# A change to a kernel

A Trainium2 kernel in raw Bass. Each change is traced through the code before it is run; then its result is given, and at the end why.

## The inputs

From the reference program:

~~~python
kernel_name = 'mk_seq_postln_d4_jaxref_r4_6b13e6'
~~~

The reference program's inputs, by name, type and shape:

~~~text
L0_attn_x: float32 [2, 1024, 1024]
L0_attn_Wqk_w: float32 [256, 1024]
L0_attn_Wqk_b: float32 [256]
L0_attn_Wv_w: float32 [128, 1024]
L0_attn_Wv_b: float32 [128]
L0_attn_Wo_w: float32 [1024, 128]
L0_attn_Wo_b: float32 [1024]
L0_ffn_up: float32 [16, 64, 256]
L0_ffn_down: float32 [16, 256, 64]
L0_ffn_perm: int32 [1024]
L1_attn_conv_w: float32 [3, 1024, 768]
L1_attn_conv_b: float32 [768]
L1_attn_wq: float32 [256, 16, 64]
L1_attn_bq: float32 [16, 64]
L1_attn_wk: float32 [256, 16, 64]
L1_attn_bk: float32 [16, 64]
L1_attn_wv: float32 [256, 16, 64]
L1_attn_bv: float32 [16, 64]
L1_attn_wo: float32 [16, 64, 256]
L1_attn_bo: float32 [256]
L1_attn_proj_w: float32 [256, 1024]
L1_attn_proj_b: float32 [1024]
L1_ffn_weight: float32 [1024, 1024]
L1_ffn_bias: float32 [1024]
L1_ffn_gate_w: float32 [8, 1024]
L1_ffn_in_channel_scale: float32 [8, 1024]
L1_ffn_out_channel_scale: float32 [8, 1024]
L2_attn_in_proj_w: float32 [1024, 4096]
L2_attn_conv_w: float32 [2048, 4]
L2_attn_conv_b: float32 [2048]
L2_attn_x_proj_w: float32 [96, 2048]
L2_attn_dt_proj_w: float32 [2048, 64]
L2_attn_dt_bias: float32 [2048]
L2_attn_A_log: float32 [2048, 16]
L2_attn_D_param: float32 [2048]
L2_attn_out_proj_w: float32 [1024, 2048]
L2_attn_dt_ln_w: float32 [64]
L2_attn_B_ln_w: float32 [16]
L2_attn_C_ln_w: float32 [16]
L2_ffn_w_packed: int32 [1024, 512]
L2_ffn_w_scales: float32 [1024, 8]
L2_ffn_perm: int32 [1024]
L2_ffn_bias: float32 [1024]
L3_attn_Wqkv: float32 [1024, 768]
L3_attn_bqkv: float32 [768]
L3_attn_Wo: float32 [256, 1024]
L3_attn_bo: float32 [1024]
L3_ffn_base_W: float32 [1024, 1024]
L3_ffn_base_b: float32 [1024]
L3_ffn_router_W: float32 [15, 1024]
L3_ffn_router_b: float32 [15]
L3_ffn_A: float32 [8, 16, 1024]
L3_ffn_B: float32 [8, 1024, 16]
L3_ffn_expert_map: int32 [15]
~~~

## The kernel

This version passes the check below. Parts that the changes do not touch are left out, as marked.

~~~python
import numpy as np
import concourse.bass as bass
from concourse import mybir
from contextlib import ExitStack
F32 = mybir.dt.float32
F32R = mybir.dt.float32r
I32 = mybir.dt.int32
U32 = mybir.dt.uint32
ACT = mybir.ActivationFunctionType
ALU = mybir.AluOpType
AX = mybir.AxisListType
P = 128
D = 1024
KT = D // P
BATCH, SEQ = 2, 1024
T = BATCH * SEQ
NT = 512
CHUNKS = T // NT
PAD = 1
def cols(X, c, shift=0):
    per = SEQ // NT
    at = PAD + (c % per) * NT + shift
    return X[:, :, c // per, at:at + NT]
class Stage:
    used = []
    def __init__(self, nc, name):
        self.nc, self.name, self.ctx, self.sems = nc, name, ExitStack(), []
# ... lines 28 to 33 left out
    def sb(self, name, shape, dt=F32):
        return self.ctx.enter_context(self.nc.sbuf_tensor(f"{self.name}_{name}", shape, dt))
    def ps(self, name, shape):
        return self.ctx.enter_context(self.nc.psum_tensor(f"{self.name}_{name}", shape, F32))
    def sem(self, name):
        self.sems.append(self.nc.alloc_semaphore(f"{self.name}_{name}"))
        return self.sems[-1]
# ... lines 41 to 44 left out
class Chain:
    def __init__(self, eng, sem):
        self.eng, self.sem, self.n = eng, sem, 0
    def link(self, ins):
        self.n += 1
        ins.then_inc(self.sem, 1)
        self.eng.wait_ge(self.sem, self.n)
class LayerNorm:
# ... lines 53 to 59 stand in the diff
        self.halved = s.sem("ln_halved")
        self.summed = s.sem("ln_summed")
        self.mean = s.sem("ln_mean")
        self.centred = s.sem("ln_centred")
        self.squared = s.sem("ln_squared")
        self.sqsummed = s.sem("ln_sqsummed")
# ... lines 66 to 71 stand in the diff
        return [slice(q * w, (q + 1) * w) for q in range(n)]
# ... lines 73 to 88 stand in the diff
        g.tensor_tensor(a, z[:, 0:2], z[:, 2:4], ALU.add).then_inc(self.halved, 1)
        g.wait_ge(z_ok, i * KT + 8)
        g.tensor_tensor(b, z[:, 4:6], z[:, 6:8], ALU.add).then_inc(self.halved, 1)
        g.wait_ge(self.halved, 4 * i + 2)
        g.tensor_tensor(a, a, b, ALU.add).then_inc(self.summed, 1)
    def g_sqsums(self, g, i):
        sq = self.sq
        g.wait_ge(self.squared, self.PARTS * i + 1)
        g.tensor_tensor(sq[:, 0:2], sq[:, 0:2], sq[:, 2:4], ALU.add).then_inc(self.halved, 1)
        g.wait_ge(self.squared, self.PARTS * i + 2)
        g.tensor_tensor(sq[:, 4:6], sq[:, 4:6], sq[:, 6:8], ALU.add).then_inc(self.halved, 1)
        g.wait_ge(self.halved, 4 * i + 4)
        g.tensor_tensor(sq[:, 0:2], sq[:, 0:2], sq[:, 4:6], ALU.add).then_inc(self.sqsummed, 1)
    def t_mean(self, t, i):
# ... lines 103 to 105 left out
        t.matmul(self.stats[:, 0, :], self.K.mean_w[:, :], self.part[:, 0], start=True, stop=False)
        t.matmul(self.stats[:, 0, :], self.K.mean_w[:, :], self.part[:, 1], start=False, stop=True).then_inc(self.mean, 1)
    def t_var(self, t, i):
        t.wait_ge(self.sqsummed, i + 1)
        if i:
            t.wait_ge(self.done, i)
        t.matmul(self.stats[:, 1, :], self.K.mean_w[:, :], self.sq[:, 0], start=True, stop=False)
        t.matmul(self.stats[:, 1, :], self.K.mean_w[:, :], self.sq[:, 1], start=False, stop=True).then_inc(self.var, 1)
    def t_mean_tile(self, t, m, z_ok):
        i = CHUNKS - 1
# ... lines 116 to 122 stand in the diff
        i = CHUNKS - 1
        t.wait_ge(self.done, i)
        for q, ks in enumerate(self.parts(i)):
            t.wait_ge(self.squared, self.PARTS * i + q + 1)
            for k in range(ks.start, ks.stop):
                last = t.matmul(self.stats[:, 1, :], self.K.mean_w[:, :], self.sq[:, k], start=k == 0, stop=k == KT - 1)
        last.then_inc(self.var, 1)
    def a_square(self, a, i):
        if i:
# ... lines 132 to 138 stand in the diff
class Consts:
    def __init__(self, nc, ctx):
        sb = lambda n, s: ctx.enter_context(nc.sbuf_tensor(n, s, F32))
        self.X = sb("state", [P, KT, BATCH, PAD + SEQ + PAD])
        self.mean_w = sb("mean_w", [P, P])
        self.eps = sb("eps", [P, 1])
        self.eps6 = sb("eps6", [P, 1])
        self.ident = sb("ident", [P, P])
        self.one = sb("one", [P, 1])
        self.out_stored = ctx.enter_context(nc.semaphore("out_stored"))
        with nc.semaphore("const_set") as set_, nc.Block() as block:
            @block.vector
            def _(v):
                v.memset(self.mean_w[:, :], 1.0 / D)
# ... lines 153 to 155 left out
                for b in range(BATCH):
                    v.memset(self.X[:, :, b, 0:PAD], 0.0)
                    v.memset(self.X[:, :, b, PAD + SEQ:], 0.0)
            @block.gpsimd
            def _(g):
                g.memset(self.ident[:, :], 0.0).then_inc(set_, 1)
                g.wait_ge(set_, 1)
                g.affine_select(out=self.ident[:, :], in_=self.ident[:, :], compare_op=ALU.not_equal,
                                fill=1.0, base=0, pattern=[[-1, P]], channel_multiplier=1)
ACC = 4
class DenseLN:
    NZ = 2
    MEAN_AT, VAR_AT = 0, 3
    CENTRE_AT, SCALE_AT = 0, 4
    TILE_SUMS_AT = {5: (0, 1, 2), 6: (3, 4), 7: (5, 6)}
    def __init__(self, s, K, acc=ACC):
        self.s, self.K, self.ln, self.ACC = s, K, LayerNorm(s, K, self.NZ), acc
        self.acc = s.ps("acc", [P, acc, NT])
        self.acc_ready = s.sem("acc_ready")
        self.acc_free = s.sem("acc_free")
        self.v_order = s.sem("v_order")
    def t_before(self, t, i): pass
    def v_before(self, v, i): pass
    def a_before(self, a, i): pass
    def t_after(self, t, i, m): pass
    def v_after(self, v, i, m): pass
    def a_after(self, a, i): pass
    def t_start(self, t): pass
    def v_start(self, v): pass
    def a_start(self, a): pass
# ... lines 186 to 195 left out
    def tensor(self, t):
        self.t_start(t)
        for i in range(CHUNKS):
            self.t_before(t, i)
            for m in range(KT):
                n = i * KT + m
                if n >= self.ACC:
                    t.wait_ge(self.acc_free, n - self.ACC + 1)
                self.t_tile(t, i, m, self.acc[:, n % self.ACC, :]).then_inc(self.acc_ready, 1)
                self.t_stats(t, n)
                if i == CHUNKS - 1:
                    for k in self.TILE_SUMS_AT.get(m, ()):
                        self.ln.t_mean_tile(t, k, self.acc_free)
                self.t_after(t, i, m)
        for n in range(CHUNKS * KT, (CHUNKS + 1) * KT):
            self.t_stats(t, n)
        self.ln.t_mean_tile(t, KT - 1, self.acc_free)
        self.ln.t_var_last(t)
    def v_stats(self, v, n):
        i = self.due(n, self.CENTRE_AT)
        if i is not None:
            self.ln.v_centre(v, i)
        i = self.due(n, self.SCALE_AT)
        if i is not None:
            self.ln.v_scale(v, i, self.link, cols(self.K.X, i))
    def vector(self, v):
        self.link = Chain(v, self.v_order).link
        self.v_start(v)
        for i in range(CHUNKS):
            self.v_before(v, i)
# ... lines 226 to 234 stand in the diff
        for n in range(CHUNKS * KT, (CHUNKS + 1) * KT):
            self.v_stats(v, n)
        self.ln.v_centre(v, CHUNKS - 1)
        self.ln.v_scale(v, CHUNKS - 1, self.link, cols(self.K.X, CHUNKS - 1))
    def gpsimd(self, g): pass
    def run(self, nc):
        with nc.Block() as block:
# ... lines 242 to 245 left out
            def _(g):
                self.gpsimd(g)
                for i in range(CHUNKS - 1):
                    self.ln.g_sums(g, i, self.acc_free)
                    self.ln.g_sqsums(g, i)
# ... lines 251 to 259 left out
    def scalar(self, a):
        self.a_start(a)
        for i in range(CHUNKS):
            self.a_before(a, i)
            if i:
                self.ln.a_square(a, i - 1)
                self.ln.a_std(a, i - 1)
            self.a_after(a, i)
        self.ln.a_square(a, CHUNKS - 1)
        self.ln.a_std(a, CHUNKS - 1)
class ThinLN(DenseLN):
    NZ = 3
    MEAN_AT, VAR_AT = 3, 8
    CENTRE_AT, SCALE_AT = 3, 9
HEADS, HE = 8, 16
HD = HEADS * HE
# ... lines 276 to 280 left out
class L0Attn:
    def __init__(self, nc, K, w):
        self.nc, self.K, self.w = nc, K, w
    def project(self, s, o):
        nc, K, w = self.nc, self.K, self.w
        W = s.sb("W", [P, KT, 3 * HD])
# ... lines 287 to 289 left out
        acc = s.ps("acc", [P, 4, NT])
        vacc = s.ps("vacc", [P, 2, NT])
        idx_in, b_in = s.sem("idx_in"), s.sem("b_in")
        idx2_ok = s.sem("idx2_ok")
        w_in = [s.sem(f"w_in{k}") for k in range(KT)]
        x_in = [[s.sem(f"x_in{k}_{b_}") for b_ in range(BATCH)] for k in range(KT)]
        acc_ready, hi_ok, lo_ok = s.sem("acc_ready"), s.sem("hi_ok"), s.sem("lo_ok")
        v_ready, v_ok = s.sem("v_ready"), s.sem("v_ok")
        with nc.Block() as block:
            @block.sync
            def _(e):
                e.dma_start(idx[:, :], w["perm"]).then_inc(idx_in, 16)
                e.dma_start(b[:, :], w["qk_b"]).then_inc(b_in, 16)
# ... lines 303 to 314 left out
            def _(v):
                v.wait_ge(idx_in, 16)
                for b_ in range(BATCH):
                    v.tensor_scalar(idx2[:, :, b_], idx[:, :], float(BATCH), float(b_), ALU.mult, ALU.add).then_inc(idx2_ok, 1)
# ... lines 319 to 362 left out
    def attend(self, s, o):
        nc, K, w = self.nc, self.K, self.w
# ... lines 365 to 370 left out
        Kk = s.sb("K", [P, G, SEQ], F32R)
# ... lines 372 to 391 left out
        with nc.Block() as block:
# ... lines 393 to 473 left out
            def _(t):
                t.wait_ge(sel_ok, 2)
                for n, (b, g) in enumerate(steps):
                    for c in range(NST):
                        h = g * G + c // 2
                        at = b * SEQ + (c % 2) * NT
# ... lines 480 to 534 left out
class L0Out(ThinLN):
    def __init__(self, s, K, w, oT):
        super().__init__(s, K)
        self.w, self.oT = w, oT
        self.idx = s.sb("idx", [P, KT], I32)
        self.rows = s.sb("rows", [P, KT, GROUPS * P + 1])
        self.W = s.sb("W", [P, GROUPS, D])
        self.tp = s.ps("tp", [P, 2, NT])
        self.idx_in = s.sem("idx_in")
        self.rows_in = [s.sem(f"rows_in{k}") for k in range(KT)]
        self.turned = s.sem("turned")
        self.w_ok = s.sem("w_ok")
# ... lines 547 to 553 left out
    def t_start(self, t):
        for k in range(KT):
            t.wait_ge(self.rows_in[k], 16)
            for g in range(GROUPS):
                n = k * GROUPS + g
                if n >= 2:
                    t.wait_ge(self.w_ok, n - 1)
                t.transpose(self.tp[:, n % 2, 0:P], self.rows[:, k, g * P:(g + 1) * P], self.K.ident[:, :]).then_inc(self.turned, 1)
        t.wait_ge(self.w_ok, KT * GROUPS)
    def a_start(self, a):
        for k in range(KT):
            for g in range(GROUPS):
                n = k * GROUPS + g
                a.wait_ge(self.turned, n + 1)
                a.activation(self.W[:, g, k * P:(k + 1) * P], self.tp[:, n % 2, 0:P], ACT.Copy).then_inc(self.w_ok, 1)
    def v_start(self, v):
        for k in range(KT):
            v.wait_ge(self.rows_in[k], 16)
# ... lines 572 to 575 left out
    def v_tile(self, v, i, m, acc, z, x):
        return v.scalar_tensor_tensor(z, acc, self.rows[:, m, GROUPS * P:], x, ALU.add, ALU.add)
# ... lines 578 to 583 left out
            o.hi = s1.sb("hi", [P, 2, T], F32R)
            o.lo = s1.sb("lo", [P, 2, T], F32R)
# ... lines 586 to 604 left out
class L0Ffn(DenseLN):
    H, DH, M = 16, 64, 256
    MT = M // P
    def __init__(self, s, K, w):
        super().__init__(s, K, acc=2)
        self.w = w
        self.up = s.sb("up", [P, KT, 2, self.M])
        self.down = s.sb("down", [P, self.H, self.MT, self.DH])
        self.g = s.sb("g", [P, 2, 2, self.MT, NT])
        self.ups = s.ps("ups", [P, 2, self.MT, NT])
        self.zeroed = s.sem("zeroed")
        self.up_in = s.sem("up_in")
        self.down_in = s.sem("down_in")
        self.up_ready = s.sem("up_ready")
        self.g_ok = s.sem("g_ok")
# ... lines 620 to 636 left out
    def t_start(self, t):
        t.wait_ge(self.zeroed, 2)
        t.wait_ge(self.up_in, 32)
        self.t_up(t, 0)
        t.wait_ge(self.down_in, 16)
# ... lines 642 to 651 left out
    def v_tile(self, v, i, m, acc, z, x):
        return v.tensor_tensor(z, acc, x, ALU.add)
    def scalar(self, a):
        for n in range(CHUNKS * KT):
            i, m = divmod(n, KT)
            for j in range(2):
                a.wait_ge(self.up_ready, 2 * n + j + 1)
                if n >= 2:
                    a.wait_ge(self.acc_ready, n - 1)
                a.activation(self.g[:, n % 2, j], self.ups[:, j], ACT.Gelu).then_inc(self.g_ok, 1)
            if i and m == 2:
                self.ln.a_square(a, i - 1)
            if i and m == 4:
                self.ln.a_std(a, i - 1)
        self.ln.a_square(a, CHUNKS - 1)
        self.ln.a_std(a, CHUNKS - 1)
def unpermute(nc, K, w, scratch):
    with Stage(nc, "unperm") as s:
# ... lines 670 to 674 left out
        with nc.Block() as block:
# ... lines 676 to 688 left out
            def _(e):
                e.dma_start(idx[:, :], w["perm"]).then_inc(idx_in, 16)
                rows = scratch.rearrange("(k p b) t -> b p k t", p=P, b=BATCH)
# ... lines 692 to 695 left out
def l0_ffn(nc, K, w):
    with Stage(nc, "l0ffn") as s:
        L0Ffn(s, K, w).run(nc)
    scratch = nc.dram_tensor("l0_state_rows", (D * BATCH, SEQ), F32, kind="Internal").ap()
# ... lines 700 to 707 left out
BLK = 128
UNIT = 256
MASKED = -1.0e9
def conv(nc, K, w, qkv):
# ... lines 712 to 715 left out
    with Stage(nc, "l1conv") as s:
# ... lines 717 to 723 left out
        acc = s.ps("acc", [P, 2, 4, HALF])
        w_in = [s.sem(f"w_in{j}") for j in range(2)]
        mid_in = s.sem("mid_in")
        b_in = s.sem("b_in")
# ... lines 728 to 824 left out
def block_attention(nc, K, w, qkv):
    UNITS = T // UNIT
    HH = 8
    STEPS = UNIT // BLK * (BHEADS // HH)
    place = [(h % 2) * (HH // 2) + h // 2 for h in range(HH)]
    with Stage(nc, "l1att") as s:
# ... lines 831 to 843 left out
        sc = s.ps("sc", [P, HH, BLK])
        tp = s.ps("tp", [P, HH, BLK])
        op = s.ps("op", [P, HH // 2, BLK])
        w_in = s.sem("w_in")
# ... lines 848 to 850 left out
        shifted, exped, p_ok = s.sem("shifted"), s.sem("exped"), s.sem("p_ok")
        turned, pt_ok = s.sem("turned"), s.sem("pt_ok")
# ... lines 853 to 857 left out
        with nc.Block() as block:
# ... lines 859 to 869 left out
            def _(t):
# ... lines 871 to 887 left out
                for u in range(UNITS):
                    at = u * UNIT
# ... lines 890 to 933 left out
            def _(v):
                link = Chain(v, order).link
                v.wait_ge(mask_ok, 2)
                for n in range(UNITS * STEPS):
# ... lines 938 to 941 left out
                    v.scalar_tensor_tensor(x, sc[:, :, :], DH ** -0.5, mask[:, None, :].to_broadcast([P, HH, BLK]), ALU.mult, ALU.add).then_inc(masked, 1)
                    v.wait_ge(masked, n + 1)
                    link(v.tensor_reduce(row[:, 0, :], x, AX.X, ALU.max))
                    v.tensor_tensor(x, x, row[:, 0, :, None].to_broadcast([P, HH, BLK]), ALU.subtract).then_inc(shifted, 1)
# ... lines 946 to 948 left out
                    v.tensor_tensor(x, x, row[:, 2, :, None].to_broadcast([P, HH, BLK]), ALU.mult).then_inc(p_ok, 1)
            @block.scalar
            def _(a):
                a.wait_ge(w_in, 16 * 8)
                n_pj = 0
                def evac(dst, width, bias=None):
# ... lines 955 to 957 left out
                    (a.activation(dst, src, ACT.Copy) if bias is None else
                     a.activation(dst, src, ACT.Identity, bias=bias)).then_inc(pj_ok, 1)
                    n_pj += 1
                def exp(n):
                    a.wait_ge(shifted, n + 1)
                    a.activation(S[:, n % 2], S[:, n % 2], ACT.Exp).then_inc(exped, 1)
                for u in range(UNITS):
# ... lines 965 to 973 left out
                    for st in range(STEPS):
# ... lines 975 to 978 left out
                        a.wait_ge(turned, n + 1)
                        a.activation(PT[:, n % 2], tp[:, :, :], ACT.Copy).then_inc(pt_ok, 1)
# ... lines 981 to 989 left out
class L1Proj(ThinLN):
    def __init__(self, s, K, w, o):
        super().__init__(s, K)
        self.w, self.o = w, o
        self.W = s.sb("W", [P, WK, D])
        self.b = s.sb("b", [P, KT])
        self.w_in, self.b_in = s.sem("w_in"), s.sem("b_in")
    def sync(self, e):
        e.dma_start(self.W[:, :, :], self.w["proj_w"]).then_inc(self.w_in, 16)
        e.dma_start(self.b[:, :], self.w["proj_b"]).then_inc(self.b_in, 16)
    def v_start(self, v):
        v.wait_ge(self.b_in, 16)
    def t_start(self, t):
        t.wait_ge(self.w_in, 16)
    def t_tile(self, t, i, m, acc):
        for k in range(WK):
            last = t.matmul(acc, self.W[:, k, m * P:(m + 1) * P], self.o[:, k, i * NT:(i + 1) * NT], start=k == 0, stop=k == WK - 1)
        return last
    def v_tile(self, v, i, m, acc, z, x):
        return v.scalar_tensor_tensor(z, acc, self.b[:, m:m + 1], x, ALU.add, ALU.add)
# ... lines 1010 to 1018 left out
def host_l1attn(i):
    cw = i['L1_attn_conv_w']
    return dict(conv_w=cw.reshape(3, KT, P, 6, P).transpose(3, 2, 0, 1, 4), conv_b=i['L1_attn_conv_b'].reshape(6, P).T,
        wq=pk(i['L1_attn_wq'].reshape(W3, HW), WK), wk=pk(i['L1_attn_wk'].reshape(W3, HW), WK), wv=pk(i['L1_attn_wv'].reshape(W3, HW), WK),
        bq=i['L1_attn_bq'].reshape(8, P).T, bk=i['L1_attn_bk'].reshape(8, P).T, bv=i['L1_attn_bv'].reshape(8, P).T,
        wo=pk(i['L1_attn_wo'].reshape(HW, W3), 8), bo=i['L1_attn_bo'].reshape(2, P).T,
# ... lines 1025 to 1044 stand in the diff
        self.probs = s.sem("probs")
# ... lines 1046 to 1069 stand in the diff
        link(v.tensor_reduce(self.row[:, 0, :], lg, AX.X, ALU.max))
        v.tensor_tensor(self.p[:, :, :], lg, self.row[:, 0, :, None].to_broadcast([P, QT, E]),
                        ALU.subtract).then_inc(self.shifted, 1)
    def a_exp(self, a, j):
        a.wait_ge(self.shifted, j + 1)
        a.activation(self.p[:, :, :], self.p[:, :, :], ACT.Exp).then_inc(self.exped, 1)
# ... lines 1076 to 1084 stand in the diff
        link(v.tensor_tensor(self.p[:, :, :], self.p[:, :, :], r, ALU.mult))
        for q in range(QT):
            link(v.max(self.best[:, q, :], self.p[:, q, :]))
        for q in range(QT):
            link(v.match_replace(out=self.rest[:, q, :], in_to_replace=self.best[:, q, :], in_values=self.p[:, q, :], imm_value=0.0))
# ... lines 1090 to 1195 stand in the diff
        a.wait_ge(self.outsc, n + 1)
        if n >= 2:
            a.wait_ge(self.acc_free, n - 1)
        a.activation(self.os[:, n % 2, :], self.scaleps[:, 1, :], ACT.Copy).then_inc(self.os_ok, 1)
# ... lines 1200 to 1222 stand in the diff
    with Stage(nc, "l1ffn") as s:
        L1Ffn(s, K, w).run(nc)
def fm(w, cols_=None):
    return np.ascontiguousarray(w.reshape(KT, P, -1).transpose(1, 0, 2))
def host_l1ffn(i):
    return dict(gate=fm(i['L1_ffn_gate_w'].T), bias=i['L1_ffn_bias'].reshape(8,128).T, in_channel=i['L1_ffn_in_channel_scale'],
        out_channel=i['L1_ffn_out_channel_scale'], weight_T=i['L1_ffn_weight'].T)
class L3Ffn(DenseLN):
# ... lines 1231 to 1237 stand in the diff
        self.A = s.sb("A", [P, KT, P])
        self.B = s.sb("B", [P, D])
        self.b = s.sb("b", [P, KT])
# ... lines 1241 to 1246 left out
        self.loraps = s.ps("loraps", [P, 2, NT])
        self.w_in = [s.sem(f"w_in{k}") for k in range(KT)]
        self.small_in = s.sem("small_in")
# ... lines 1250 to 1256 left out
    def sync(self, e):
        e.dma_start(self.r.gate[:, :, :], self.w["router"]).then_inc(self.r.gate_in, 16)
        e.dma_start(self.r.gate_b[:, :], self.w["router_b"].to_broadcast([P, self.N])).then_inc(self.r.gate_in, 16)
        e.dma_start(self.b[:, :], self.w["base_b"]).then_inc(self.small_in, 16)
        e.dma_start(self.map_i[:, :], self.w["expert_map"]).then_inc(self.small_in, 16)
        e.dma_start(self.A[:, :, :], self.w["A"]).then_inc(self.ab_in, 16)
        e.dma_start(self.B[:, :], self.w["B"]).then_inc(self.ab_in, 16)
        for k in range(KT):
            e.dma_start(self.W[:, k, :], self.w["base_T"][k * P:(k + 1) * P, :]).then_inc(self.w_in[k], 16)
    def gpsimd(self, g):
# ... lines 1267 to 1274 stand in the diff
        t.wait_ge(self.spread_ok, 1)
    def v_start(self, v):
        v.wait_ge(self.small_in, 32)
        v.wait_ge(self.r.gate_in, 32)
        v.wait_ge(self.iota_ok, 1)
        self.link(v.tensor_copy(self.map[:, :], self.map_i[:, :]))
        v.wait_ge(self.r.zeroed, 2)
        v.tensor_scalar(self.spread[0:self.N, :], self.expert[:, :], self.map[:, 0:1], None, ALU.is_equal).then_inc(self.spread_ok, 1)
        self.r.v_first(v, self.link)
    def t_before(self, t, i):
        t.wait_ge(self.r.rT_ready, i + 1)
        if i:
            t.wait_ge(self.er_ok, i)
            t.wait_ge(self.hw_ok, i)
        t.matmul(self.loraps[:, 0, :], self.spread[:, :], self.r.rT[:, i % 2, :], start=True, stop=True).then_inc(self.er, 1)
        x = cols(self.K.X, i)
        for k in range(KT):
            last = t.matmul(self.loraps[:, 1, :], self.A[:, k, :], x[:, k, :], start=k == 0, stop=k == KT - 1)
        last.then_inc(self.h, 1)
    def a_before(self, a, i):
        a.wait_ge(self.er, i + 1)
# ... lines 1296 to 1304 stand in the diff
        if i >= 2:
            v.wait_ge(self.acc_ready, (i - 1) * KT)
        v.tensor_tensor(self.hw[:, i % 2, :], self.loraps[:, 1, :], self.w_er[:, :], ALU.mult).then_inc(self.hw_ok, 1)
    def t_tile(self, t, i, m, acc):
        x = cols(self.K.X, i)
        for k in range(KT):
            if i == m == 0:
                t.wait_ge(self.w_in[k], 16)
            t.matmul(acc, self.W[:, k, m * P:(m + 1) * P], x[:, k, :], start=k == 0, stop=False)
        if m == 0:
            t.wait_ge(self.hw_ok, i + 1)
        return t.matmul(acc, self.B[:, m * P:(m + 1) * P], self.hw[:, i % 2, :], start=False, stop=True)
    def v_tile(self, v, i, m, acc, z, x):
# ... lines 1318 to 1333 stand in the diff
def host_l3ffn(i):
    return dict(router=fm(i['L3_ffn_router_W'].T), router_b=i['L3_ffn_router_b'].reshape(1,15), base_b=i['L3_ffn_base_b'].reshape(8,128).T,
        expert_map=i['L3_ffn_expert_map'].reshape(15,1), A=fm(i['L3_ffn_A'].reshape(128,1024).T), B=i['L3_ffn_B'].transpose(0,2,1).reshape(128,1024),
        base_T=i['L3_ffn_base_W'].T)
DIN = 2048
CT = DIN // P
NS = 16
R = 64
TAP = 4
# ... lines 1343 to 1345 left out
def l2_inproj(nc, K, w, xc_dram, ssm_dram):
    with Stage(nc, "l2in") as s:
        W = s.sb("W", [P, 2, KT, P])
# ... lines 1349 to 1356 left out
        sq = s.sb("sq", [P, CHUNKS, NT])
        rs = s.sb("rs", [P, CHUNKS, NT])
        acc = s.ps("acc", [P, 4, NT])
        ssm = s.ps("ssm", [P, CHUNKS, NT])
        w_in = [s.sem(f"w_in{j}") for j in range(2)]
        small_in = s.sem("small_in")
        meanw_ok, pad_ok = s.sem("meanw_ok"), s.sem("pad_ok")
        acc_ready, xp_ok = s.sem("acc_ready"), s.sem("xp_ok")
# ... lines 1365 to 1368 left out
        with nc.Block() as block:
            @block.sync
            def _(e):
                for j in range(2):
                    e.dma_start(W[:, j], w["in_x"][j]).then_inc(w_in[j], 16)
                for dst, name in ((cw, "conv_w"), (cb, "conv_b"), (lnw, "ln_w"), (Wx, "x_proj")):
                    e.dma_start(dst[:], w[name]).then_inc(small_in, 16)
                for ct in range(CT):
                    if ct + 2 < CT:
                        e.wait_ge(acc_ready, CHUNKS * (ct + 1))
                        e.dma_start(W[:, ct % 2], w["in_x"][ct + 2]).then_inc(w_in[ct % 2], 16)
# ... lines 1380 to 1382 left out
                e.dma_start(ssm_dram.rearrange("p (c t) -> p c t", t=NT), sq[:, :, :]).then_inc(ssm_out, 16)
# ... lines 1384 to 1399 left out
            def _(t):
# ... lines 1401 to 1406 left out
                t.wait_ge(small_in, 64)
# ... lines 1408 to 1426 left out
            def _(a):
# ... lines 1428 to 1435 left out
                for ct in range(CT):
                    for i in range(CHUNKS):
# ... lines 1438 to 1442 left out
                        at = TAP - 1 + h * NT
# ... lines 1444 to 1472 left out
NSG = NS // SGR
BLKS = NT // P
def l2_scan(nc, K, w, xc_dram, ssm_dram, y_dram):
    SLOTS = 7
    with Stage(nc, "l2scan") as s:
# ... lines 1478 to 1501 left out
        small_in = s.sem("small_in")
        a_ok = s.sem("a_ok")
        w_in = [s.sem(f"w_in{j}") for j in range(2)]
# ... lines 1505 to 1510 left out
        turned, dtxT_ok = s.sem("turned"), s.sem("dtxT_ok")
# ... lines 1512 to 1524 left out
        with nc.Block() as block:
# ... lines 1526 to 1653 left out
            def _(a):
# ... lines 1655 to 1668 left out
                def gate(q):
# ... lines 1670 to 1695 left out
                for st in range(STEPS):
# ... lines 1697 to 1714 left out
                    if st >= 2:
                        back, at = divmod(st - 2, NSG)
# ... lines 1717 to 1810 left out
class L2Out(DenseLN):
    def __init__(self, s, K, w, y_dram):
        super().__init__(s, K)
        self.w, self.y_dram = w, y_dram
        self.W = s.sb("W", [P, 2, CT, P])
        self.y = s.sb("y", [P, 2, CT, NT])
        self.w_in = [s.sem(f"w_in{j}") for j in range(2)]
        self.y_in = [s.sem(f"y_in{j}") for j in range(2)]
# ... lines 1819 to 1841 left out
    def v_tile(self, v, i, m, acc, z, x):
        return v.tensor_tensor(z, acc, x, ALU.add)
def l2_attn(nc, K, w):
    xc_dram = nc.dram_tensor("l2_xc", (CT, P, T), F32, kind="Internal").ap()
    ssm_dram = nc.dram_tensor("l2_ssm", (P, T), F32, kind="Internal").ap()
    y_dram = nc.dram_tensor("l2_y", (CT, P, T), F32, kind="Internal").ap()
# ... lines 1848 to 1851 left out
def host_l2attn(i):
# ... lines 1853 to 1861 left out
    chan = lambda a: a.reshape(CT, P, -1).transpose(1, 0, 2)
    return dict(in_x=tile(wi[:, :DIN]), in_z=tile(wi[:, DIN:]), conv_w=chan(i['L2_attn_conv_w']), conv_b=chan(i['L2_attn_conv_b'])[..., 0],
        ln_w=lnw, x_proj=chan(xpw), dt_proj=dtp, A_log=chan(i['L2_attn_A_log']), dt_bias=chan(i['L2_attn_dt_bias'])[..., 0],
        D=chan(i['L2_attn_D_param'])[..., 0], out_w=i['L2_attn_out_proj_w'].T.reshape(CT, P, KT, P).transpose(2, 1, 0, 3))
# ... lines 1866 to 1915 left out
class L2Ffn(DenseLN):
    def __init__(self, s, K, w_rows, bias):
        super().__init__(s, K)
        self.W = s.sb("W", [P, KT, D])
        self.b = s.sb("b", [P, KT])
        self.w_rows, self.bias = w_rows, bias
        self.w_in = [s.sem(f"w_in{k}") for k in range(KT)]
        self.b_in = s.sem("b_in")
# ... lines 1924 to 1927 left out
    def v_start(self, v):
        v.wait_ge(self.b_in, 16)
# ... lines 1930 to 1936 left out
    def v_tile(self, v, i, m, acc, z, x):
        return v.scalar_tensor_tensor(z, acc, self.b[:, m:m + 1], x, ALU.add, ALU.add)
def l2_ffn(nc, K, w):
    scratch = nc.dram_tensor("l2_rows", (D, D), F32, kind="Internal").ap()
# ... lines 1941 to 1946 left out
DA = D // 4
DK = DA // P
QTS = SEQ // P
def l3_project(nc, K, w, qk, vt):
    with Stage(nc, "l3proj") as s:
        W = s.sb("W", [P, KT, 3 * DA])
        b = s.sb("b", [P, 2 * DK])
        acc = s.ps("acc", [P, 4, NT])
        vacc = s.ps("vacc", [P, 2, NT])
        w_in = [s.sem(f"w_in{k}") for k in range(KT)]
        b_in = s.sem("b_in")
        acc_ready, acc_ok, v_ready, v_ok = (s.sem(x) for x in ("acc_ready", "acc_ok", "v_ready", "v_ok"))
# ... lines 1959 to 1998 left out
def l3_attend(nc, K, w, qk, vt, oT):
    with Stage(nc, "l3att") as s:
        bv = s.sb("bv", [P, DK])
        E = s.sb("E", [P, 2, SEQ])
# ... lines 2003 to 2008 left out
        sc, nm, exped, e_ok, turned, pt_ok, op_ready, o_ok = (
            s.sem(x) for x in ("sc", "nm", "exped", "e_ok", "turned", "pt_ok", "op_ready", "o_ok"))
# ... lines 2011 to 2085 left out
class L3Out(ThinLN):
    def __init__(self, s, K, w, o):
        super().__init__(s, K)
        self.w, self.o = w, o
        self.W = s.sb("W", [P, DK, D])
        self.b = s.sb("b", [P, KT])
        self.w_in, self.b_in = s.sem("w_in"), s.sem("b_in")
# ... lines 2093 to 2095 left out
    def v_start(self, v):
        v.wait_ge(self.b_in, 16)
    def t_start(self, t):
        t.wait_ge(self.w_in, 16)
# ... lines 2100 to 2103 left out
    def v_tile(self, v, i, m, acc, z, x):
        return v.scalar_tensor_tensor(z, acc, self.b[:, m:m + 1], x, ALU.add, ALU.add)
# ... lines 2106 to 2120 left out
def store_state(nc, K, out):
    with nc.Block() as block:
        @block.sync
        def _(e):
            rows = out.rearrange("(k p) (b t) -> b p k t", p=P, b=BATCH)
# ... lines 2126 to 2131 left out
        K = Consts(nc, ctx)
# ... lines 2133 to 2170 left out
~~~

## The check

Each version is built for the chip and then run in the instruction-level simulator with its race detector on. The run must end, and the outputs must be finite and agree with the reference within bounds. A version can fail by a data race, a semaphore race, a deadlock, NaN or inf, wrong values, a read of memory that it has not written, or a refusal by the build. The simulator fills memory that was never written with NaN and refuses most reads of bytes that still belong to an earlier tile.

## Change 1, to the kernel above

~~~diff
--- before.py
+++ after.py
@@ -53,7 +53,7 @@
     PARTS, LAST_PARTS = 2, 4
     def __init__(self, s, K, nz=2):
         self.s, self.K, self.nz = s, K, nz
-        self.z = s.sb("z", [P, nz, KT, NT])
+        self.z = s.sb("z", [P, nz, KT, NT]) if nz else None
         self.sq = s.sb("sq", [P, KT, NT])
         self.part = s.sb("part", [P, 4, NT])
         self.stats = s.ps("stats", [P, 2, NT])
@@ -66,6 +66,8 @@
         self.var = s.sem("ln_var")
         self.stdok = s.sem("ln_std")
         self.done = s.sem("ln_done")
+    def chunk(self, i):
+        return self.z[:, i % self.nz] if self.nz else cols(self.K.X, i)
     def parts(self, i):
         n = self.LAST_PARTS if i == CHUNKS - 1 else self.PARTS
         w = KT // n
@@ -73,16 +75,16 @@
     def v_centre(self, v, i):
         v.wait_ge(self.mean, i + 1)
         for ks in self.parts(i):
-            z = self.z[:, i % self.nz, ks]
+            z = self.chunk(i)[:, ks]
             m = self.stats[:, 0:1, :].to_broadcast([P, ks.stop - ks.start, NT])
             v.tensor_tensor(z, z, m, ALU.subtract).then_inc(self.centred, 1)
     def v_scale(self, v, i, link, out):
         v.wait_ge(self.stdok, i + 1)
         link(v.reciprocal(self.stats[:, 1, :], self.stats[:, 1, :]))
         r = self.stats[:, 1:2, :].to_broadcast([P, KT, NT])
-        v.tensor_tensor(out, self.z[:, i % self.nz], r, ALU.mult).then_inc(self.done, 1)
+        v.tensor_tensor(out, self.chunk(i), r, ALU.mult).then_inc(self.done, 1)
     def g_sums(self, g, i, z_ok):
-        z, a, b = self.z[:, i % self.nz], self.part[:, 0:2], self.part[:, 2:4]
+        z, a, b = self.chunk(i), self.part[:, 0:2], self.part[:, 2:4]
         g.wait_ge(z_ok, i * KT + 4)
         if i:
             g.wait_ge(self.mean, i)
@@ -116,7 +118,7 @@
         if m == 0:
             t.wait_ge(self.centred, self.PARTS * i)
         t.wait_ge(z_ok, i * KT + m + 1)
-        last = t.matmul(self.stats[:, 0, :], self.K.mean_w[:, :], self.z[:, i % self.nz, m], start=m == 0, stop=m == KT - 1)
+        last = t.matmul(self.stats[:, 0, :], self.K.mean_w[:, :], self.chunk(i)[:, m], start=m == 0, stop=m == KT - 1)
         if m == KT - 1:
             last.then_inc(self.mean, 1)
     def t_var_last(self, t):
@@ -132,7 +134,7 @@
             a.wait_ge(self.var, i)
         for q, ks in enumerate(self.parts(i)):
             a.wait_ge(self.centred, self.PARTS * i + q + 1)
-            a.activation(self.sq[:, ks], self.z[:, i % self.nz, ks], ACT.Square).then_inc(self.squared, 1)
+            a.activation(self.sq[:, ks], self.chunk(i)[:, ks], ACT.Square).then_inc(self.squared, 1)
     def a_std(self, a, i):
         a.wait_ge(self.var, i + 1)
         a.activation(self.stats[:, 1, :], self.stats[:, 1, :], ACT.Sqrt, bias=self.K.eps[:, :]).then_inc(self.stdok, 1)
@@ -226,9 +228,9 @@
             for m in range(KT):
                 n = i * KT + m
                 v.wait_ge(self.acc_ready, n + 1)
-                if m == 0 and i >= self.NZ:
+                if self.NZ and m == 0 and i >= self.NZ:
                     v.wait_ge(self.ln.done, i - self.NZ + 1)
-                self.v_tile(v, i, m, self.acc[:, n % self.ACC, :], self.ln.z[:, i % self.NZ, m, :],
+                self.v_tile(v, i, m, self.acc[:, n % self.ACC, :], self.ln.chunk(i)[:, m, :],
                             cols(self.K.X, i)[:, m, :]).then_inc(self.acc_free, 1)
                 self.v_stats(v, n)
                 self.v_after(v, i, m)
@@ -1025,20 +1027,22 @@
         proj_w=pk(i['L1_attn_proj_w'], 2), proj_b=i['L1_attn_proj_b'].reshape(8, P).T)
 QT = NT // P
 class Router:
-    def __init__(self, s, K, E, rT_used, top=None):
-        self.s, self.K, self.E, self.top = s, K, E, top
+    def __init__(self, s, K, E, rT_used, top=None, stack=False, lgT=None):
+        self.s, self.K, self.E, self.top, self.stack = s, K, E, top, stack
         self.gate = s.sb("gate", [P, KT, E])
         self.gate_b = s.sb("gate_b", [P, E]) if top else None
+        self.lgT = s.sb("lgT", [E, NT])[:, :] if lgT is None else lgT
         self.p = s.sb("p", [P, QT, E])
-        self.kept = s.sb("kept", [P, QT, E])
-        self.rest = s.sb("rest", [P, QT, E])
-        self.best = s.sb("best", [P, QT, 8])
+        self.kept = s.sb("kept", [P, QT, P if stack else E])
+        self.rest = s.sb("rest", [P, QT, E]) if top else None
+        self.best = s.sb("best", [P, QT, 8]) if top else None
         self.row = s.sb("row", [P, 2, QT])
-        self.rT = s.sb("rT", [P, 2, NT])
+        self.rT = s.sb("rT", [P, 2, NT], F32R if stack else F32)
         self.ps = s.ps("router", [P, NT])
-        self.psT = s.ps("routerT", [E, NT])
         self.gate_in = s.sem("gate_in")
         self.zeroed = s.sem("zeroed")
+        self.scored = s.sem("scored")
+        self.lgT_ok = s.sem("lgT_ok")
         self.logits = s.sem("logits")
         self.shifted = s.sem("shifted")
         self.exped = s.sem("exped")
@@ -1046,24 +1050,32 @@
         self.turned = s.sem("turned")
         self.rT_ready = s.sem("rT_ready")
         self.rT_used = rT_used
-    def t_logits(self, t, j):
+    def t_score(self, t, j):
         if j == 0:
             t.wait_ge(self.gate_in, 16 * (2 if self.top else 1))
         else:
-            t.wait_ge(self.shifted, j)
+            t.wait_ge(self.rT_ready, j)
         x = cols(self.K.X, j)
+        for k in range(KT):
+            last = t.matmul(self.ps[0:self.E, :], self.gate[:, k, :], x[:, k, :], start=k == 0, stop=k == KT - 1)
+        last.then_inc(self.scored, 1)
+    def a_lgT(self, a, j):
+        a.wait_ge(self.scored, j + 1)
+        if j:
+            a.wait_ge(self.logits, j)
+        a.activation(self.lgT, self.ps[0:self.E, :], ACT.Copy).then_inc(self.lgT_ok, 1)
+    def t_logits(self, t, j):
+        t.wait_ge(self.lgT_ok, j + 1)
         for q in range(QT):
-            for k in range(KT):
-                last = t.matmul(self.ps[:, q * self.E:(q + 1) * self.E], x[:, k, q * P:(q + 1) * P], self.gate[:, k, :],
-                                start=k == 0, stop=k == KT - 1)
+            last = t.transpose(self.ps[:, q * self.E:(q + 1) * self.E], self.lgT[:, q * P:(q + 1) * P], self.K.ident[0:self.E, 0:self.E])
         last.then_inc(self.logits, 1)
     def v_shift(self, v, j, link):
         E = self.E
         v.wait_ge(self.logits, j + 1)
-        if j:
-            v.wait_ge(self.turned, j)
         lg = self.ps[:, 0:QT * E].rearrange("p (q e) -> p q e", e=E)
         if self.top:
+            if j:
+                v.wait_ge(self.turned, j)
             v_b = self.gate_b[:, None, :].to_broadcast([P, QT, E])
             link(v.tensor_tensor(self.rest[:, :, :], lg, v_b, ALU.add))
             lg = self.rest[:, :, :]
@@ -1076,9 +1088,17 @@
     def v_probs(self, v, j, link):
         E = self.E
         v.wait_ge(self.exped, j + 1)
+        if j:
+            v.wait_ge(self.turned, j)
         link(v.tensor_reduce(self.row[:, 0, :], self.p[:, :, :], AX.X, ALU.add))
         link(v.reciprocal(self.row[:, 1, :], self.row[:, 0, :]))
         r = self.row[:, 1, :, None].to_broadcast([P, QT, E])
+        if self.stack:
+            four = self.kept[:, :, :].rearrange("p q (j e) -> p q j e", j=4)
+            for q4 in range(4):
+                last = v.tensor_tensor(four[:, :, q4, 0:E], self.p[:, :, :], r, ALU.mult)
+            last.then_inc(self.probs, 1)
+            return
         if not self.top:
             v.tensor_tensor(self.kept[:, :, :], self.p[:, :, :], r, ALU.mult).then_inc(self.probs, 1)
             return
@@ -1090,106 +1110,142 @@
         v.tensor_tensor(self.kept[:, :, :], self.p[:, :, :], self.rest[:, :, :], ALU.subtract).then_inc(self.probs, 1)
     def t_turn(self, t, j):
         t.wait_ge(self.probs, j + 1)
-        if j:
-            t.wait_ge(self.rT_ready, j)
+        rows = P if self.stack else self.E
         for q in range(QT):
-            last = t.transpose(self.psT[0:self.E, q * P:(q + 1) * P], self.kept[:, q, :], self.K.ident[:, :])
+            last = t.transpose(self.ps[0:rows, q * P:(q + 1) * P], self.kept[:, q, :], self.K.ident[:, :])
         last.then_inc(self.turned, 1)
-    def v_rT(self, v, j):
+    def v_rT(self, v, j, link):
         v.wait_ge(self.turned, j + 1)
         if j >= 2:
             v.wait_ge(self.rT_used, (j - 1) * KT)
-        v.tensor_copy(self.rT[0:self.E, j % 2, :], self.psT[0:self.E, :]).then_inc(self.rT_ready, 1)
-    def t_after(self, t, i, m):
-        if i + 1 < CHUNKS and m == 1:
-            self.t_logits(t, i + 1)
-        if i + 1 < CHUNKS and m == 4:
-            self.t_turn(t, i + 1)
-    def v_after(self, v, i, m, link):
-        if i + 1 < CHUNKS and m == 1:
-            self.v_shift(v, i + 1, link)
-        if i + 1 < CHUNKS and m == 2:
-            self.v_probs(v, i + 1, link)
-        if i + 1 < CHUNKS and m == 4:
-            self.v_rT(v, i + 1)
+        if not self.stack:
+            v.tensor_copy(self.rT[0:self.E, j % 2, :], self.ps[0:self.E, :]).then_inc(self.rT_ready, 1)
+            return
+        link(v.tensor_copy(self.rT[:, j % 2, :], self.ps[:, :]))
+        for at in (32, 96):
+            part = self.rT[at:at + 32, j % 2, :]
+            last = v.tensor_tensor(part, self.ps[at:at + 32, :], part.bitcast(F32), ALU.subtract)
+        last.then_inc(self.rT_ready, 1)
     def g_zero(self, g, operand):
-        g.memset(self.rT[:, :, :], 0.0).then_inc(self.zeroed, 1)
+        g.memset(self.kept[:, :, :] if self.stack else self.rT[:, :, :], 0.0).then_inc(self.zeroed, 1)
         g.memset(operand, 0.0).then_inc(self.zeroed, 1)
     def v_first(self, v, link):
         v.wait_ge(self.zeroed, 2)
         self.v_shift(v, 0, link)
         self.v_probs(v, 0, link)
-        self.v_rT(v, 0)
+        self.v_rT(v, 0, link)
     def t_first(self, t):
+        self.t_score(t, 0)
         self.t_logits(t, 0)
         self.t_turn(t, 0)
 class L1Ffn(DenseLN):
     E = 8
+    NZ = 0
+    SCALE_AT = 4
     def __init__(self, s, K, w):
-        super().__init__(s, K, acc=2)
+        super().__init__(s, K, acc=3)
         self.w = w
-        self.r = Router(s, K, self.E, self.acc_ready)
-        self.W = s.sb("W", [P, KT, D])
+        self.xf = s.sb("xf", [P, 2, NT])
+        self.r = Router(s, K, self.E, self.acc_ready, stack=True, lgT=self.xf[0:self.E, 0, :])
+        self.W = s.sb("W", [P, KT, D], F32R)
         self.b = s.sb("b", [P, KT])
-        self.chan = s.sb("chan", [P, 2, D])
-        self.xs = s.sb("xs", [P, KT, NT])
+        self.chan = s.sb("chan", [P, 2, D], F32R)
+        self.stage = self.ln.sq[:, :, :].rearrange("p (a h) t -> p a (h t)", a=4)
+        self.raw = self.stage[:, 0:2]
+        self.hi = s.sb("hi", [P, 2, KT, NT], F32R)
+        self.lo = s.sb("lo", [P, 2, KT, NT], F32R)
         self.os = s.sb("os", [P, 2, NT])
         self.scaleps = s.ps("scaleps", [P, 2, NT])
         self.w_in = [s.sem(f"w_in{k}") for k in range(KT)]
-        self.small_in = s.sem("small_in")
+        self.b_in = s.sem("b_in")
+        self.raw_in = s.sem("raw_in")
+        self.chan_hi, self.chan_lo = s.sem("chan_hi"), s.sem("chan_lo")
         self.signed = s.sem("signed")
         self.insc = s.sem("insc")
-        self.xs_ok = s.sem("xs_ok")
+        self.xf_ok, self.hi_ok, self.lo_ok = s.sem("xf_ok"), s.sem("hi_ok"), s.sem("lo_ok")
         self.outsc = s.sem("outsc")
         self.os_ok = s.sem("os_ok")
     def sync(self, e):
         e.dma_start(self.r.gate[:, :, :], self.w["gate"]).then_inc(self.r.gate_in, 16)
-        e.dma_start(self.b[:, :], self.w["bias"]).then_inc(self.small_in, 16)
+        e.dma_start(self.b[:, :], self.w["bias"]).then_inc(self.b_in, 16)
         e.wait_ge(self.r.zeroed, 2)
-        e.dma_start(self.chan[0:self.E, 0, :], self.w["in_channel"]).then_inc(self.small_in, 16)
-        e.dma_start(self.chan[0:self.E, 1, :], self.w["out_channel"]).then_inc(self.small_in, 16)
+        for at in range(0, P, 32):
+            for a, name in enumerate(("in_channel", "out_channel")):
+                e.dma_start(self.raw[at:at + self.E, a, :], self.w[name]).then_inc(self.raw_in, 16)
         for k in range(KT):
-            e.dma_start(self.W[:, k, :], self.w["weight_T"][k * P:(k + 1) * P, :]).then_inc(self.w_in[k], 16)
+            if k == 2:
+                e.wait_ge(self.chan_lo, 1)
+            if k >= 4:
+                e.wait_ge(self.signed, k - 3)
+            e.dma_start(self.stage[:, (k + 2) % 4], self.w["weight_T"][k * P:(k + 1) * P, :]).then_inc(self.w_in[k], 16)
     def gpsimd(self, g):
-        self.r.g_zero(g, self.chan[:, :, :])
+        self.r.g_zero(g, self.raw)
+    def t_scale(self, t, i, k):
+        n = i * KT + k
+        if k == 0:
+            t.wait_ge(self.r.rT_ready, i + 1)
+        if n == 0:
+            t.wait_ge(self.chan_lo, 1)
+        else:
+            t.wait_ge(self.xf_ok, n)
+        t.matmul(self.scaleps[:, 0, :], self.chan[:, 0, k * P:(k + 1) * P], self.r.rT[:, i % 2, :],
+                 start=True, stop=True).then_inc(self.insc, 1)
+    def v_product(self, v, i, k):
+        v.wait_ge(self.insc, i * KT + k + 1)
+        if i or k >= 2:
+            v.wait_ge(self.lo_ok, i * KT + k - 1)
+        v.tensor_tensor(self.xf[:, k % 2, :], cols(self.K.X, i)[:, k, :], self.scaleps[:, 0, :], ALU.mult).then_inc(self.xf_ok, 1)
+    def a_hi(self, a, i, k):
+        a.wait_ge(self.xf_ok, i * KT + k + 1)
+        if k == 0 and i >= 2:
+            a.wait_ge(self.acc_ready, (i - 1) * KT)
+        a.activation(self.hi[:, i % 2, k, :], self.xf[:, k % 2, :], ACT.Copy).then_inc(self.hi_ok, 1)
+    def v_lo(self, v, i, k):
+        v.wait_ge(self.hi_ok, i * KT + k + 1)
+        v.tensor_tensor(self.lo[:, i % 2, k, :], self.xf[:, k % 2, :], self.hi[:, i % 2, k, :].bitcast(F32), ALU.subtract).then_inc(self.lo_ok, 1)
+    def t_start(self, t):
+        self.r.t_first(t)
+        for k in range(KT):
+            self.t_scale(t, 0, k)
+    def v_start(self, v):
+        v.wait_ge(self.chan_hi, 1)
+        v.wait_ge(self.raw_in, 16 * 8)
+        v.tensor_tensor(self.chan[64:P], self.raw[64:P], self.chan[64:P].bitcast(F32), ALU.subtract).then_inc(self.chan_lo, 1)
+        self.r.v_first(v, self.link)
+        for k in range(KT):
+            self.v_product(v, 0, k)
+            if k:
+                self.v_lo(v, 0, k - 1)
+        self.v_lo(v, 0, KT - 1)
+        v.wait_ge(self.b_in, 16)
     def a_start(self, a):
+        a.wait_ge(self.raw_in, 16 * 8)
+        a.activation(self.chan[:, :, :], self.raw, ACT.Copy).then_inc(self.chan_hi, 1)
+        self.r.a_lgT(a, 0)
         self.r.a_exp(a, 0)
         for k in range(KT):
             a.wait_ge(self.w_in[k], 16)
-            a.activation(self.W[:, k, :], self.W[:, k, :], ACT.Sign).then_inc(self.signed, 1)
-    def t_start(self, t):
-        self.r.t_first(t)
-        t.wait_ge(self.small_in, 48)
-    def v_start(self, v):
-        v.wait_ge(self.small_in, 48)
-        self.r.v_first(v, self.link)
-    def t_before(self, t, i):
-        t.wait_ge(self.r.rT_ready, i + 1)
-        for m in range(KT):
-            if i or m:
-                t.wait_ge(self.xs_ok, i * KT + m)
-            t.matmul(self.scaleps[:, 0, :], self.chan[:, 0, m * P:(m + 1) * P], self.r.rT[:, i % 2, :],
-                     start=True, stop=True).then_inc(self.insc, 1)
-    def v_before(self, v, i):
-        x = cols(self.K.X, i)
-        if i:
-            v.wait_ge(self.acc_ready, i * KT)
-        for m in range(KT):
-            v.wait_ge(self.insc, i * KT + m + 1)
-            v.tensor_tensor(self.xs[:, m, :], x[:, m, :], self.scaleps[:, 0, :], ALU.mult).then_inc(self.xs_ok, 1)
+            a.activation(self.W[:, k, :], self.stage[:, (k + 2) % 4], ACT.Sign).then_inc(self.signed, 1)
+            self.a_hi(a, 0, k)
     def t_tile(self, t, i, m, acc):
         n = i * KT + m
+        ahead = 2 * (m - 4) if m >= 4 and i + 1 < CHUNKS else None
+        if ahead is not None:
+            self.t_scale(t, i + 1, ahead)
         if n:
             t.wait_ge(self.os_ok, n)
-        sc = t.matmul(self.scaleps[:, 1, :], self.chan[:, 1, m * P:(m + 1) * P], self.r.rT[:, i % 2, :],
-                      start=True, stop=True)
-        sc.then_inc(self.outsc, 1)
+        t.matmul(self.scaleps[:, 1, :], self.chan[:, 1, m * P:(m + 1) * P], self.r.rT[:, i % 2, :],
+                 start=True, stop=True).then_inc(self.outsc, 1)
         for k in range(KT):
             if n == 0:
                 t.wait_ge(self.signed, k + 1)
             if m == 0:
-                t.wait_ge(self.xs_ok, i * KT + k + 1)
-            last = t.matmul(acc, self.W[:, k, m * P:(m + 1) * P], self.xs[:, k, :], start=k == 0, stop=k == KT - 1)
+                t.wait_ge(self.lo_ok, i * KT + k + 1)
+            if k == KT // 2 and ahead is not None:
+                self.t_scale(t, i + 1, ahead + 1)
+            W = self.W[:, k, m * P:(m + 1) * P]
+            t.matmul(acc, W, self.hi[:, i % 2, k, :], start=k == 0, stop=False)
+            last = t.matmul(acc, W, self.lo[:, i % 2, k, :], start=False, stop=k == KT - 1)
         return last
     def a_os(self, a, i, m):
         n = i * KT + m
@@ -1200,23 +1256,48 @@
     def v_tile(self, v, i, m, acc, z, x):
         n = i * KT + m
         v.wait_ge(self.os_ok, n + 1)
-        self.link(v.tensor_tensor(z, acc, self.os[:, n % 2, :], ALU.mult))
-        return v.scalar_tensor_tensor(z, z, self.b[:, m:m + 1], x, ALU.add, ALU.add)
+        os = self.os[:, n % 2, :]
+        self.link(v.tensor_tensor(os, acc, os, ALU.mult))
+        return v.scalar_tensor_tensor(x, os, self.b[:, m:m + 1], x, ALU.add, ALU.add)
     def t_after(self, t, i, m):
-        self.r.t_after(t, i, m)
+        if i + 1 < CHUNKS:
+            if m == 0:
+                self.r.t_score(t, i + 1)
+            if m == 1:
+                self.r.t_logits(t, i + 1)
+            if m == 3:
+                self.r.t_turn(t, i + 1)
     def v_after(self, v, i, m):
-        self.r.v_after(v, i, m, self.link)
+        if i + 1 < CHUNKS:
+            if m == 1:
+                self.r.v_shift(v, i + 1, self.link)
+            if m == 2:
+                self.r.v_probs(v, i + 1, self.link)
+            if m == 3:
+                self.r.v_rT(v, i + 1, self.link)
+            if m >= 4:
+                for k in (2 * (m - 4), 2 * (m - 4) + 1):
+                    self.v_product(v, i + 1, k)
+                for k in (2 * (m - 4), 2 * (m - 4) + 1):
+                    self.v_lo(v, i + 1, k)
     def scalar(self, a):
         self.a_start(a)
         for i in range(CHUNKS):
+            more = i + 1 < CHUNKS
             for m in range(KT):
                 self.a_os(a, i, m)
+                if more and m == 1:
+                    a.wait_ge(self.lo_ok, (i + 1) * KT)
+                    self.r.a_lgT(a, i + 1)
                 if i and m == 1:
                     self.ln.a_square(a, i - 1)
-                if i + 1 < CHUNKS and m == 3:
+                if more and m == 2:
                     self.r.a_exp(a, i + 1)
-                if i and m == 4:
+                if i and m == 3:
                     self.ln.a_std(a, i - 1)
+                if more and m >= 4:
+                    for k in (2 * (m - 4), 2 * (m - 4) + 1):
+                        self.a_hi(a, i + 1, k)
         self.ln.a_square(a, CHUNKS - 1)
         self.ln.a_std(a, CHUNKS - 1)
 def l1_ffn(nc, K, w):
@@ -1231,7 +1312,7 @@
     N, E, R = 15, 8, 16
     SCALING = 2.0
     def __init__(self, s, K, w):
-        super().__init__(s, K, acc=2)
+        super().__init__(s, K, acc=3)
         self.w = w
         self.r = Router(s, K, self.N, self.acc_ready, top=8)
         self.W = s.sb("W", [P, KT, D])
@@ -1267,8 +1348,6 @@
         self.r.g_zero(g, self.spread[:, :])
         g.iota(self.expert[:, :], pattern=[[1, self.E], [0, self.R]], base=0, channel_multiplier=0,
                allow_small_or_imprecise_dtypes=True).then_inc(self.iota_ok, 1)
-    def a_start(self, a):
-        self.r.a_exp(a, 0)
     def t_start(self, t):
         self.r.t_first(t)
         t.wait_ge(self.ab_in, 32)
@@ -1296,9 +1375,21 @@
         if i:
             a.wait_ge(self.hw_ok, i)
         a.activation(self.w_er[:, :], self.loraps[:, 0, :], ACT.Copy, scale=self.SCALING).then_inc(self.er_ok, 1)
-    def a_after(self, a, i):
-        if i + 1 < CHUNKS:
-            self.r.a_exp(a, i + 1)
+    def scalar(self, a):
+        self.r.a_lgT(a, 0)
+        self.r.a_exp(a, 0)
+        for i in range(CHUNKS):
+            self.a_before(a, i)
+            if i:
+                self.ln.a_square(a, i - 1)
+            if i + 1 < CHUNKS:
+                self.r.a_lgT(a, i + 1)
+            if i:
+                self.ln.a_std(a, i - 1)
+            if i + 1 < CHUNKS:
+                self.r.a_exp(a, i + 1)
+        self.ln.a_square(a, CHUNKS - 1)
+        self.ln.a_std(a, CHUNKS - 1)
     def v_before(self, v, i):
         v.wait_ge(self.h, i + 1)
         v.wait_ge(self.er_ok, i + 1)
@@ -1318,16 +1409,18 @@
         return v.scalar_tensor_tensor(z, acc, self.b[:, m:m + 1], x, ALU.add, ALU.add)
     def t_after(self, t, i, m):
         if i + 1 < CHUNKS and m == 1:
+            self.r.t_score(t, i + 1)
+        if i + 1 < CHUNKS and m == 2:
             self.r.t_logits(t, i + 1)
         if i + 1 < CHUNKS and m == 7:
             self.r.t_turn(t, i + 1)
     def v_after(self, v, i, m):
-        if i + 1 < CHUNKS and m == 1:
+        if i + 1 < CHUNKS and m == 2:
             self.r.v_shift(v, i + 1, self.link)
         if i + 1 < CHUNKS and m == 6:
             self.r.v_probs(v, i + 1, self.link)
         if i + 1 < CHUNKS and m == 7:
-            self.r.v_rT(v, i + 1)
+            self.r.v_rT(v, i + 1, self.link)
 def l3_ffn(nc, K, w):
     with Stage(nc, "l3ffn") as s:
         L3Ffn(s, K, w).run(nc)
~~~

### Trace

1. The diff, hunk by hunk.
 - LayerNorm: `z` is optional. `chunk(i)` returns the z slot, or the X columns when `nz` is 0. `v_centre`, `v_scale`, `g_sums`, `t_mean_tile` and `a_square` go through it.
 - DenseLN.vector: the `done` wait is skipped for NZ 0, and the z operand becomes `chunk(i)[:, m, :]`.
 - Router: `routerT` is gone. `lgT`, `scored` and `lgT_ok` are new, `kept` is widened to 128 under `stack`, rT is F32R under `stack`, and logits now come by score, copy and transpose.
 - `v_shift`, `v_probs`, `t_turn`, `v_rT`: waits on `turned` and `rT_ready` move, and one PSUM bank `ps` serves everything.
 - L1Ffn: NZ 0, acc 3, `xf`, `hi`, `lo`, F32R `W` and `chan`, `stage` and `raw` laid over `ln.sq`, and new `t_scale`, `v_product`, `a_hi`, `v_lo` interleaved with the tiles.
 - L3Ffn: acc 3, its own `scalar`, and router calls at other m.

2. PSUM. L1Ffn: acc 3, stats 2, router 1, scaleps 2, giving 8 banks. L3Ffn: acc 3, stats 2, router 1, loraps 2, giving 8. Both fit exactly.

3. SBUF in L1Ffn, bytes per partition.
 - Constants: X 8·2·1026·4 = 65664; mean_w and ident 1024; eps, eps6 and one 12. Total 66700.
 - Stage: sq 16384, part 8192, xf 4096, gate 256, p 128, kept 2048, row 32, rT 4096, W 32768, b 32, chan 8192, hi 32768, lo 32768, os 4096. Total 145856.
 - Together 212556. The Trainium skill's SBUF page gives 224 KiB less 16 KiB, about 208 KiB, or about 212,800 bytes. It fits by about 250 bytes; rounding three 4-byte constants to 32 adds 84. Tight, but inside.

4. Does the single `ps` bank have overlapping users?
 - `t_score(j)` waits `rT_ready` j, after `v_rT(j-1)` has read.
 - `t_logits` waits `lgT_ok`, after ScalarE's read.
 - `v_shift` waits `logits`.
 - `t_turn` waits `probs`, which follows `exped` and so `shifted`.
 - `v_rT` waits `turned`.
 Every handover has a wait. `v_shift` lost its `turned` wait in the stacked form, but `logits` j+1 follows `scored` j+1, which follows `rT_ready` j. Closed.

5. Is `lgT` over `xf[0:8, 0, :]` safe? `a_lgT(1)` runs after `a.wait_ge(self.lo_ok, (i + 1) * KT)`, that is 8 at i = 0, so the last readers of `xf` are done. `v_product(1, 0)` needs `insc`, which needs `rT_ready` 2, after the transposes. Closed.

6. Is `stage` over `ln.sq` safe?
 - Gpsimd zeroes slots 0 and 1, and the DMAs wait `zeroed` 2.
 - Eight DMAs give `raw_in` 128, as waited.
 - Weight k goes to slot (k+2)%4: 2, 3, 0, 1, 2 and so on. k = 2 waits `chan_lo`; k = 4 waits `signed` 1, which frees slot 2; k = 7 waits `signed` 4.
 - The first `a_square` comes after `centred`, which follows PE work that waited on `signed` 8.
 Closed.

7. Stacked algebra. rT rows 0-31 and 64-95 are rounded, 32-63 and 96-127 are remainders. `chan` rows 0-63 are rounded, 64-127 remainders. The contraction gives all four products, and unused rows are zero from `kept` and `raw`. The subtractions start at partitions 32, 64 and 96, with at most one PSUM input. Closed.

8. Start-up in L1Ffn.
 - PE runs `t_first`, then `t_scale(0, 0..7)`, waiting `chan_lo` 1, then `xf_ok` 1..7.
 - V runs `v_product(0, k)` with `v_lo(0, k-1)` between; product 2 waits `lo_ok` 1, already issued.
 - ACT runs Sign k then `a_hi(0, k)`.
 Sign k depends on DMA k, which depends on `signed` k-3, so progress holds. After start-up, `insc`, `xf_ok`, `hi_ok` and `lo_ok` stand at 8.

9. Steady loop, i = 0, m = 0..3.
 - PE: m = 0 tile then `t_score(1)`; m = 1 tile then `t_logits(1)`; m = 3 tile then `t_turn(1)`.
 - ACT: m = 1 `a_os` then `a_lgT(1)`; m = 2 `a_os` then `a_exp(1)`.
 - V: m = 1 `v_shift(1)`, m = 2 `v_probs(1)`, m = 3 `v_rT(1)`.
 `a_os` at n waits `acc_free` n-1, and PE at n waits `os_ok` n and `acc_free` n-2, all from earlier tiles. `rT_ready` reaches 2, and `acc_ready` stands at 4 after tile 3.

10. i = 0, m = 4 on PE.
 - `ahead = 2 * (m - 4)` is 0, and `i + 1 < CHUNKS` holds. `t_scale(1, 0)` has n = 8: `t.wait_ge(self.xf_ok, n)` asks 8, which is met. `insc` becomes 9.
 - `os_ok` 4 is met, `outsc` becomes 5, and k = 0..3 run.
 - At `if k == KT // 2 and ahead is not None:` PE calls `t_scale(1, 1)`, n = 9, and waits `xf_ok` >= 9.
 Who raises `xf_ok` to 9?

11. Only `v_product` increments `xf_ok`, and the ninth is `v_product(1, 0)`. VectorE issues it in `v_after` under `if m >= 4:` at m = 4 of chunk 0. The vector loop for m = 4 begins `v.wait_ge(self.acc_ready, n + 1)` with n = 4, so `acc_ready` >= 5. The `v_after` call stands below that wait and below `v_tile`.

12. `acc_ready` 5 is put on the matmul that `t_tile` returns: `self.t_tile(t, i, m, ...).then_inc(self.acc_ready, 1)`. That is the k = 7 `lo` matmul of tile 4, which PE issues after the wait from step 10. PE waits for `xf_ok` 9 from VectorE, and VectorE waits for `acc_ready` 5 from PE.

13. Could another path break the cycle? At m = 3 `v_after` issues only `v_rT`, so no product precedes tile 4. L1Ffn overrides neither `tensor` nor `vector`; its `v_before` is removed, and `DenseLN.v_before` is `pass`. ACT's `a_hi(1, 0)` waits `xf_ok` 9 as well and cannot help. The third acc bank does not help, since the missing increment belongs to the very tile that is stalled. The cycle is certain on every schedule.

14. L3Ffn, briefly. PE scores at m = 1, transposes at m = 2 and turns at m = 7. ACT's `a_lgT(i + 1)` follows `a_square(i - 1)`, whose `centred` comes from V at m = 0. `a_std` needs PE at m = 3, past `t_logits` at m = 2. No cycle there.

15. Weighing. The space margin is thin but positive, and the aliases and bank handovers are ordered. The fault met in L1Ffn is the wait placed halfway through tile 4 of the first chunk, whose producer is queued behind that same tile's completion. The forecast is that the run stops with PE and VectorE waiting on each other.

Verdict before the run: it deadlocks (chance of passing: 3 in 100).

### Result

The version deadlocked.

~~~text
DeadlockException: Deadlock detected!
simulate(): machine quiescent with 30 timeline(s) still parked — deadlock:
  core 0 I-10155: parked on SemWait { wait: SyncWait { sync_type: semaphore, id: 97, ant_name: Some("barrier_Pool_Activation_PE_DVE_SP_release"), wait_mode: sem_ge_imm, wait_value: Some(1), wait_reg: None }, receive_overhead_ns: 0 }
  core 0 I-8601: parked on SemWait { wait: SyncWait { sync_type: semaphore, id: 112, ant_name: Some("l1ffn_acc_free"), wait_mode: sem_ge_imm, wait_value: Some(8), wait_reg: None }, receive_overhead_ns: 35 }
  core 0 I-8796: parked on SemWait { wait: SyncWait { sync_type: semaphore, id: 138, ant_name: Some("l1ffn_xf_ok"), wait_mode: sem_ge_imm, wait_value: Some(9), wait_reg: None }, receive_overhead_ns: 29 }
[cut]
~~~

## Trying a fix

Steps 10 to 13 found it: the wait on `l1ffn_xf_ok` for 9 is `t_scale(1, 1)` inside tile 4. The wait on `l1ffn_acc_free` for 8 is GpSimd's `g_sums(0)`, starved behind it. The message is cut. `v_product(1, 0)` must move ahead of VectorE's wait for tile 4.

~~~diff
--- before.py
+++ after.py
@@ -1276,9 +1276,12 @@
             if m == 3:
                 self.r.v_rT(v, i + 1, self.link)
+                self.v_product(v, i + 1, 0)
             if m >= 4:
-                for k in (2 * (m - 4), 2 * (m - 4) + 1):
-                    self.v_product(v, i + 1, k)
-                for k in (2 * (m - 4), 2 * (m - 4) + 1):
-                    self.v_lo(v, i + 1, k)
+                k = 2 * (m - 4)
+                self.v_product(v, i + 1, k + 1)
+                self.v_lo(v, i + 1, k)
+                self.v_lo(v, i + 1, k + 1)
+                if m < KT - 1:
+                    self.v_product(v, i + 1, k + 2)
     def scalar(self, a):
         self.a_start(a)
~~~

Each even product now precedes the tile in whose middle PE waits for it, and PE issues its scale matmul before that tile. Product k + 2 still follows `v_lo` of k, so the two `xf` slots stay guarded, and eight products per chunk remain. `lgT` is read before `rT_ready` rises. The new risk is VectorE waiting earlier on `insc`, but PE reaches it without newer vector work. A race or wrong value hidden behind the deadlock remains possible. Chance of passing: 84 in 100.

The patched version passed the check.

The pass confirms that issuing the even products one tile earlier breaks the cycle, and no second fault showed in the check; the patched version was not run on a chip. The patch cures the fault and keeps the mid-tile scale matmuls. After tile 3 VectorE now waits in `v_product(i + 1, 0)` for PE to reach tile 4. No other printed wait needs mending.

## Why change 1 failed

The rule comes from the code: a wait inside a tile cannot depend on an instruction queued behind that tile's completion. Before the change `t_before` issued every input-scale matmul outside the tiles, and `v_before` issued the products ahead of VectorE's wait for the chunk's first tile, so no tile waited for work behind itself.

A chip would hang too (not run): the Trainium skill's pages give VectorE strict FIFO and in-order matmuls, and list unsatisfiable semaphore waits as a hang cause.

The trace in hindsight. Steps 10 to 13 decided it and hold, and none of them rested on left-out lines or a guess. Recounted, the 212556 bytes of step 3 and the 8 banks of step 2 stand. The pass of the patched version settles, for the check, the space, the aliasing over `ln.sq`, the stacked products and the L3Ffn order, whose lines the patch leaves as they were. The patch does reorder the `v_product` and `v_lo` calls that use `xf`, but the waits on which step 5 rests are unchanged: `v_product(1, 0)`, though issued after tile 3, still waits for `insc` behind `rT_ready` 2.

To carry over. When work for the next chunk is interleaved inside a tile, check that the producer of each mid-tile wait is queued on its engine before that engine waits for the same tile's completion.
